# A change to a kernel

A Trainium2 kernel in Tile for eight cores. Each change is traced through the code before it is run; then its result is given, and at the end why.

## The inputs

From the reference program:

~~~python
kernel_name = 'mk_decoder_postln_d1_seqx_r4_93de76'
~~~

The reference program's inputs, by name, type and shape, before any split over the cores:

~~~text
x: bfloat16 [8, 256, 512]
ctx_2048: bfloat16 [8, 256, 512]
L0_attn_Wq: bfloat16 [512, 512]
L0_attn_Wk: bfloat16 [512, 512]
L0_attn_Wv: bfloat16 [512, 512]
L0_attn_Wo: bfloat16 [512, 512]
L0_attn_Wdown: bfloat16 [32, 32]
L0_attn_Wup: bfloat16 [32, 32]
L0_xattn_decay: bfloat16 [1, 16, 1]
L0_ffn_gate_cp: bfloat16 [8134]
L0_ffn_up_cp: bfloat16 [8134]
L0_ffn_down_cp: bfloat16 [8134]
~~~

## The kernel

This version passes the check below.

~~~python
import numpy as np
import ml_dtypes
import concourse.bass as bass
from concourse import mybir
BF = mybir.dt.bfloat16
F32 = mybir.dt.float32
AF = mybir.ActivationFunctionType
OP = mybir.AluOpType
AX = mybir.AxisListType
GROUPS = [list(range(8))]
NC_PTS = 8134
N_W = 1 << 20
STEP = (NC_PTS - 1) / (N_W - 1)
EPS = 1e-5
SC = 2.0 ** -30
RCLAMP = 1e24 * SC
VMAX = float(np.finfo(np.float32).max) / 512 * SC * SC
PAD = 2 + 3 * NC_PTS + 16
def input_shard_spec():
    return {
        "x": (("core_a", "core_b", "hbm"), None, None),
        "ctx_2048": (("core_a", "core_b", "hbm"), None, None),
        "L0_attn_Wq": (("core_a", "core_b"), "hbm"),
        "L0_attn_Wk": (("core_a", "core_b"), "hbm"),
        "L0_attn_Wv": (("core_a", "core_b"), "hbm"),
        "L0_attn_Wo": (("core_a", "core_b"), "hbm"),
    }
def _catmull(f):
    return np.stack([
        0.5 * (-f + 2 * f * f - f ** 3),
        0.5 * (2 - 5 * f * f + 3 * f ** 3),
        0.5 * (f + 4 * f * f - 3 * f ** 3),
        0.5 * (-f * f + f ** 3),
    ])
def _base(r):
    return 1016 * r + (5 * r) // 8 - 2
def _spline_tables():
    p = np.arange(128.0)
    s = (p - 63.5) / 64
    basis = np.stack([s ** 0, s, 2 * s ** 2 - 1, 4 * s ** 3 - 3 * s])
    pinv = np.linalg.pinv(basis.T)
    q = np.arange(8192)
    t0 = 128 * q * STEP
    i0 = np.minimum(np.floor(t0).astype(int), NC_PTS - 2)
    d = t0 - i0
    u = d[None, :] + STEP * p[:, None]
    c0 = np.einsum("kp,jpq->jkq", pinv, _catmull(u))
    c1 = np.einsum("kp,jpq->jkq", pinv, _catmull(u - 1))
    seg0 = np.zeros((5, 4, 8192))
    seg1 = np.zeros((5, 4, 8192))
    seg0[:4] = c0
    seg1[1:] = c1
    high = u >= 1
    first = (d + STEP * 64 < 1) | (i0 >= NC_PTS - 2)
    high[:, i0 >= NC_PTS - 2] = False
    a = np.where(first, seg0, seg1)
    b = np.where(first, seg1 - seg0, seg0 - seg1)
    mask = np.where(first[None], high, ~high)
    table = np.zeros((8, 2, 2, 4, 8, 512), np.float32)
    for r in range(8):
        for half in range(2):
            qq = 1024 * r + 512 * half + np.arange(512)
            t = np.arange(512)
            start = _base(r) + 127 * (4 * half + t // 128) + t % 128
            for o in range(5):
                c = i0[qq] - 1 + o
                live = (np.abs(a[o][:, qq]).sum(0) + np.abs(b[o][:, qq]).sum(0)) > 0
                c = np.clip(c, 0, NC_PTS - 1)
                j = c - start
                assert np.all((j[live] >= 0) & (j[live] < 8)), (r, half, o)
                for kind, co in ((0, a), (1, b)):
                    for k in range(4):
                        tt = t[live]
                        np.add.at(table[r, half, kind, k], (j[live], tt), co[o, k, qq][live])
    table = table.reshape(8, 128, 512)
    lhs = np.zeros((2, 2, 4, 8, 128), np.float32)
    lhs[:] = basis[None, None, :, None, :]
    lhs = lhs.reshape(128, 128).astype(ml_dtypes.bfloat16)
    mask = mask.astype(np.float32).reshape(128, 8, 1024).transpose(1, 0, 2)
    return table.astype(ml_dtypes.bfloat16), lhs, np.ascontiguousarray(mask).astype(np.uint8)
def kernel(tc, ins, outs):
    nc = tc.nc
    PE, DVE, ACT, POOL, SP = nc.tensor, nc.vector, nc.scalar, nc.gpsimd, nc.sync
    x_d = ins["x"]
    ctx_d = ins["ctx_2048"]
    out = outs[0]
    table, basis, mask = _spline_tables()
    bf = ml_dtypes.bfloat16
    tab_d = nc.inline_tensor(table, name="spl_table")
    mask_d = nc.inline_tensor(mask, name="spl_mask")
    cst = np.zeros((128, 452), np.float32)
    cst[:, :128] = np.eye(128)
    cst[:, 128:132] = np.kron(np.eye(4), np.ones((32, 1)))
    cst[:, 132:260] = basis.astype(np.float32)
    cst[:8, 260:324] = np.tile(np.eye(8), (1, 8))
    cst[:4, 324:452] = np.kron(np.eye(4), np.ones((1, 32)))
    cst_d = nc.inline_tensor(cst.astype(bf), name="consts")
    pad_d = nc.dram_tensor("cp_pad", [PAD], BF)
    scale = float(1.0 / np.sqrt(32.0))
    from contextlib import ExitStack
    with ExitStack() as top:
        sb = top.enter_context(tc.tile_pool(name="sb", bufs=1))
        psS = top.enter_context(tc.tile_pool(name="psS", bufs=3, space=bass.MemoryType.PSUM))
        psA = top.enter_context(tc.tile_pool(name="psA", bufs=2, space=bass.MemoryType.PSUM))
        def bank(shape, dt=F32):
            return psA.tile(shape, dt, name="a", tag="a")
        def two_banks(shape):
            return psS.tile(shape, F32, name="s", tag="s")
        def evac(eng, o, i):
            if eng is ACT:
                ACT.copy(out=o, in_=i)
            else:
                eng.tensor_copy(out=o, in_=i)
        allQK = sb.tile([128, 8, 2, 2, 128], BF, name="allQK")
        allVO = sb.tile([128, 8, 2, 2, 128], BF, name="allVO")
        allGU = [sb.tile([128, 8, 2, 4, 128], BF, name=f"allGU{h}") for h in range(2)]
        allD = sb.tile([128, 8, 1024], BF, name="allD")
        every = [sb.tile([128, 8, 512], BF, name=f"every{t}") for t in range(2)]
        cc = top.enter_context(tc.collective(
            replica_groups=GROUPS, sems=7,
            shared_outs=[allQK[:], allVO[:], allGU[0][:], allGU[1][:], allD[:], every[0][:], every[1][:]]))
        top.enter_context(tc.manual_schedule())
        wqk = sb.tile([128, 2, 256], BF, name="wqk")
        wvo = sb.tile([128, 2, 256], BF, name="wvo")
        c_sb = sb.tile([128, 452], BF, name="c_sb")
        wds = sb.tile([128, 32], BF, name="wds")
        wus = sb.tile([128, 32], BF, name="wus")
        x_sb = sb.tile([128, 2, 512], BF, name="x_sb")
        ctx_sb = sb.tile([128, 2, 512], BF, name="ctx_sb")
        spl_l = c_sb[:, 132:260]
        dec = sb.tile([4, 4], BF, name="dec")
        cps = [ins[n] for n in ("L0_ffn_gate_cp", "L0_ffn_up_cp", "L0_ffn_down_cp")]
        ident = c_sb[:, 0:128]
        def stacked(w):
            return bass.AP(w.tensor, w.offset, [[0, 4], [32, 32], [1, 32]])
        wd_d, wu_d = ins["L0_attn_Wdown"], ins["L0_attn_Wup"]
        POOL.dma_start(out=pad_d[0:2], in_=cps[0][0:2])
        POOL.dma_start(out=pad_d[2 + 3 * NC_PTS:], in_=cps[0][0:PAD - 2 - 3 * NC_PTS])
        pid = POOL.partition_id()
        pid_sp = SP.partition_id()
        tab = sb.tile([128, 512], BF, name="tab")
        msk = sb.tile([128, 1024], mybir.dt.uint8, name="msk")
        cpw = sb.tile([8, 3, 1024], BF, name="cpw")
        def windows(eng, p, m):
            src0 = pad_d[bass.ds(p * 1016 + (p * 5) // 8 + m * NC_PTS, 1)]
            eng.dma_start(out=cpw[:, m, :].rearrange("j (b s) -> j b s", b=8),
                          in_=bass.AP(src0.tensor, src0.offset, [[1, 8], [127, 8], [1, 128]]))
        def pad_copy(eng, m):
            eng.dma_start(out=pad_d[2 + m * NC_PTS:2 + (m + 1) * NC_PTS], in_=cps[m][:])
        pad_copy(SP, 0)
        ACT.dma_start(out=c_sb[:], in_=cst_d[:])
        pad_copy(SP, 1)
        pad_copy(ACT, 2)
        ACT.dma_start(out=wqk[:, 0], in_=ins["L0_attn_Wq"][:, :])
        ACT.dma_start(out=wds[:], in_=stacked(wd_d[:, :]))
        SP.dma_start(out=wqk[:, 1], in_=ins["L0_attn_Wk"][:, :])
        SP.dma_start(out=x_sb[:], in_=x_d[0].rearrange("(t p) d -> p t d", p=128))
        ACT.dma_start(out=wus[:], in_=stacked(wu_d[:, :]))
        POOL.dma_start(out=tab[:], in_=tab_d[bass.ds(pid, 1), :, :].rearrange("a p t -> (a p) t"))
        POOL.dma_start(out=msk[:], in_=mask_d[bass.ds(pid, 1), :, :].rearrange("a p t -> (a p) t"))
        windows(SP, pid_sp, 0)
        windows(SP, pid_sp, 1)
        ACT.dma_start(out=wvo[:, 0], in_=ins["L0_attn_Wv"][:, :])
        ACT.dma_start(out=wvo[:, 1], in_=ins["L0_attn_Wo"][:, :])
        with nc.allow_non_contiguous_dma(reason="16 elements"):
            ACT.dma_start(out=dec[:], in_=ins["L0_xattn_decay"].rearrange("a (c h) b -> h (a c b)", h=4))
        SP.dma_start(out=ctx_sb[:], in_=ctx_d[0].rearrange("(t p) d -> p t d", p=128))
        mhalf = sb.tile([128, 1], F32, name="mhalf")
        junk = sb.tile([128, 2], F32, name="junk")
        DVE.memset(mhalf[:], -0.5)
        ACT.activation(out=junk[:, 0:1], in_=mhalf[:], func=AF.Exp)
        ones = sb.tile([128, 128], BF, name="ones")
        DVE.memset(ones[:], 1.0)
        negm = sb.tile([128, 2, 4, 128], BF, name="negm")
        DVE.memset(negm[:], 0.0)
        v_aug = sb.tile([128, 2, 16, 33], BF, name="v_aug")
        DVE.memset(v_aug[:, :, :, 32:33], 1.0)
        def block_diag(src, name):
            o = sb.tile([128, 128], BF, name=name)
            DVE.tensor_tensor(out=o[:].rearrange("p (b r) -> p b r", b=4),
                              in0=src[:].rearrange("p (o r) -> p o r", o=1).to_broadcast([128, 4, 32]),
                              in1=c_sb[:, 128:132].rearrange("p (b o) -> p b o", o=1).to_broadcast([128, 4, 32]), op=OP.mult)
            return o
        def fold(w, rhs, dst, eng):
            pw = bank([128, 2, 2, 128])
            for c in range(2):
                for i in range(2):
                    PE.matmul(pw[:, c, i], lhsT=w[:, i, 128 * c:128 * c + 128], rhs=rhs[i], start=True, stop=True)
            evac(eng, dst[:], pw[:])
        bdq = block_diag(wds, "bdq")
        mineQK = sb.tile([128, 2, 2, 128], BF, name="mineQK")
        fold(wqk, (bdq[:], bdq[:]), mineQK, DVE)
        cc.remote_dma_broadcast_einops(allQK[:], mineQK[:], remote_sem=cc.sems[0], repeat="R p c i o -> S p R c i o")
        cc.wait_inc(cc.sems[0], 16, acquire=[allQK[:]])
        bdu = block_diag(wus, "bdu")
        bdv = sb.tile([128, 128], BF, name="bdv")
        bdqT = sb.tile([128, 128], BF, name="bdqT")
        pt = bank([128, 128], BF)
        PE.transpose(pt[:], bdq[:], ident)
        ACT.copy(out=bdqT[:], in_=pt[:])
        pt = bank([128, 128])
        PE.matmul(pt[:], lhsT=bdqT[:], rhs=bdu[:], start=True, stop=True)
        ACT.copy(out=bdv[:], in_=pt[:])
        mineVO = sb.tile([128, 2, 2, 128], BF, name="mineVO")
        fold(wvo, (bdv[:], ident), mineVO, ACT)
        cc.remote_dma_broadcast_einops(allVO[:], mineVO[:], remote_sem=cc.sems[1], repeat="R p c i o -> S p R c i o")
        cc.wait_inc(cc.sems[1], 16, acquire=[allVO[:]])
        def across(W, c, i):
            return W[:].rearrange("p (oc h) c i o -> p oc h c i o", h=2)[:, :, c // 2, c % 2, i]
        mineGU = sb.tile([128, 2, 2, 4, 128], BF, name="mineGU")
        mineD = sb.tile([128, 16, 64], BF, name="mineD")
        rep = c_sb[0:8, 260:324]
        prods = {}
        def spline_in(m):
            prods[m] = sb.tile([128, 512], BF, name="prod", bufs=3)
            pr = bank([128, 512])
            for h in range(2):
                PE.matmul(pr[64 * h:64 * h + 64], lhsT=rep, rhs=cpw[:, m, 512 * h:512 * h + 512], start=True, stop=True,
                          tile_position=(0, 64 * h), skip_group_check=True)
            DVE.tensor_tensor(out=prods[m][:], in0=pr[:], in1=tab[:], op=OP.mult)
        def spline(m, half):
            AB = two_banks([128, 2, 512])
            for kind in range(2):
                lo = 64 * half + 32 * kind
                PE.matmul(AB[:, kind], lhsT=spl_l[lo:lo + 32, :], rhs=prods[m][lo:lo + 32, :], start=True, stop=(kind == 1))
            tmp = sb.tile([128, 512], BF, name="spl_tmp", bufs=3)
            DVE.tensor_tensor(out=tmp[:], in0=AB[:, 1], in1=msk[:, 512 * half:512 * half + 512], op=OP.mult)
            PE.matmul(AB[:, 0], lhsT=ident, rhs=tmp[:], start=False, stop=True)
            if m < 2:
                ACT.copy(out=mineGU[:, half, m], in_=AB[:, 0].rearrange("p (i c) -> p c i", c=4))
            else:
                ACT.copy(out=mineD[:, :, 32 * half:32 * half + 32], in_=AB[:, 0].rearrange("p (i c) -> p c i", c=16))
        def send_gu(half):
            cc.remote_dma_broadcast_einops(allGU[half][:], mineGU[:, half], remote_sem=cc.sems[2 + half],
                                           repeat="R p m c i -> S p R m c i")
            cc.wait_inc(cc.sems[2 + half], 16, acquire=[allGU[half][:]])
        def send_d():
            cc.remote_dma_broadcast_einops(allD[:].rearrange("p r (c h) -> p r c h", c=16), mineD[:], remote_sem=cc.sems[4],
                                           repeat="R p c h -> S p R c h")
            cc.wait_inc(cc.sems[4], 16, acquire=[allD[:]])
        def transposed(src):
            pt = bank([128, 4, 256], BF)
            for t in range(2):
                for c in range(4):
                    PE.transpose(pt[:, c, 128 * t:128 * t + 128], src[:, t, 128 * c:128 * c + 128], ident)
            return pt
        xT = sb.tile([128, 4, 256], BF, name="xT")
        pt = transposed(x_sb)
        DVE.tensor_copy(out=xT[:, 0:2], in_=pt[:, 0:2])
        ACT.copy(out=xT[:, 2:4], in_=pt[:, 2:4])
        kv = sb.tile([128, 4, 256], F32, name="kv")
        rT = sb.tile([128, 4, 256], BF, name="rT")
        rC = sb.tile([128, 4, 256], BF, name="rC")
        r1 = sb.tile([128, 2, 512], F32, name="r1")
        decf = sb.tile([128, 4], F32, name="decf")
        def scan_in():
            pt = transposed(ctx_sb)
            ACT.activation(out=kv[:], in_=pt[:], func=AF.Square, scale=float(np.sqrt(SC)))
            pdec = bank([128, 4])
            PE.matmul(pdec[:], lhsT=c_sb[0:4, 324:452], rhs=dec[:], start=True, stop=True)
            DVE.tensor_copy(out=decf[:], in_=pdec[:])
        def scan(c):
            DVE.tensor_tensor_scan(out=rT[:, c], data0=decf[:, c:c + 1].to_broadcast([128, 256]), data1=kv[:, c], initial=0.0,
                                   op0=OP.mult, op1=OP.add)
        def scan_out():
            DVE.tensor_scalar(out=rC[:], in0=rT[:], scalar1=-RCLAMP, scalar2=RCLAMP, op0=OP.max, op1=OP.min)
            for t in range(2):
                pr = bank([128, 512], BF)
                for c in range(4):
                    PE.transpose(pr[:, 128 * c:128 * c + 128], rC[:, c, 128 * t:128 * t + 128], ident)
                ACT.activation(out=r1[:, t], in_=pr[:], func=AF.Copy, bias=SC)
        qk = sb.tile([128, 4, 2, 256], BF, name="qk")
        nmT = sb.tile([128, 2, 4, 128], BF, name="nmT")
        yN = sb.tile([128, 2, 512], BF, name="yN")
        yT = sb.tile([128, 4, 256], BF, name="yT")
        def proj(g, eng):
            pp = bank([128, 2, 256])
            for i in range(2):
                for c in range(4):
                    PE.matmul(pp[:, i], lhsT=allQK[:, 2 * g + c // 2, c % 2, i], rhs=xT[:, c, :],
                              start=(c == 0), stop=(c == 3))
            evac(eng, qk[:, g], pp[:])
        def vproj(t, eng):
            pv = bank([128, 512])
            for c in range(4):
                PE.matmul(pv[:].rearrange("p (r o) -> p r o", r=4), lhsT=xT[:, c, 128 * t:128 * t + 128],
                          rhs=across(allVO, c, 0), start=(c == 0), stop=(c == 3))
            evac(eng, v_aug[:, t, :, 0:32], pv[:].rearrange("p (h e) -> p h e", h=16))
        def scores_max(t, gp, hp):
            s = two_banks([128, 2, 2, 256])
            for j in range(2):
                for hl in range(2):
                    lo, g = 64 * hp + 32 * hl, 2 * gp + j
                    PE.matmul(s[:, hl, j], lhsT=qk[lo:lo + 32, g, 0, 128 * t:128 * t + 128], rhs=qk[lo:lo + 32, g, 1, :],
                              start=True, stop=True)
            nm = negm[:, t, 2 * gp:2 * gp + 2].rearrange("p j (h r) -> p h j r", h=4)[:, 2 * hp:2 * hp + 2, :, 0]
            DVE.tensor_reduce(out=nm, in_=s[:], axis=AX.X, op=OP.max, negate=True)
        def max_T(t, gp):
            pn = bank([128, 2, 128], BF)
            for j in range(2):
                PE.transpose(pn[:, j], negm[:, t, 2 * gp + j], ident)
            DVE.tensor_copy(out=nmT[:, t, 2 * gp:2 * gp + 2], in_=pn[:])
        Ps = {}
        ys = {}
        def probs(t, gp, hp):
            st = two_banks([128, 2, 2, 256])
            for j in range(2):
                for kt in range(2):
                    for hl in range(2):
                        lo, g = 64 * hp + 32 * hl, 2 * gp + j
                        PE.matmul(st[:, hl, j, 128 * kt:128 * kt + 128], lhsT=qk[lo:lo + 32, g, 1, 128 * kt:128 * kt + 128],
                                  rhs=qk[lo:lo + 32, g, 0, 128 * t:128 * t + 128], start=True, stop=False)
                    for hl in range(2):
                        lo, g = 64 * hp + 32 * hl, 2 * gp + j
                        PE.matmul(st[:, hl, j, 128 * kt:128 * kt + 128], lhsT=ones[lo:lo + 32, :], rhs=nmT[lo:lo + 32, t, g, :],
                                  start=False, stop=True)
            P = sb.tile([128, 2, 2, 256], BF, name="P", bufs=6)
            ACT.activation(out=P[:], in_=st[:], func=AF.Exp, scale=scale)
            Ps[t, gp, hp] = P
        def values(t, gp):
            y = ys[t, gp] = bank([128, 8, 33])
            for hp in range(2):
                for j in range(2):
                    for hl in range(2):
                        hh = 4 * j + 2 * hp + hl
                        for kt in range(2):
                            PE.matmul(y[:, hh], lhsT=Ps[t, gp, hp][:, hl, j, 128 * kt:128 * kt + 128], rhs=v_aug[:, kt, 8 * gp + hh, :],
                                      start=(kt == 0), stop=(kt == 1))
        def normalise(t, gp):
            y = ys[t, gp]
            rc = sb.tile([128, 8, 1], F32, name="rc", bufs=2)
            DVE.reciprocal(out=rc[:], in_=y[:, :, 32:33])
            DVE.tensor_tensor(out=yN[:, t, 256 * gp:256 * gp + 256].rearrange("p (h e) -> p h e", h=8), in0=y[:, :, 0:32],
                              in1=rc[:].to_broadcast([128, 8, 32]), op=OP.mult)
        def values_T(t, gp):
            py = bank([128, 2, 128], BF)
            for j in range(2):
                PE.transpose(py[:, j], yN[:, t, 256 * gp + 128 * j:256 * gp + 128 * j + 128], ident)
            ACT.copy(out=yT[:, 2 * gp:2 * gp + 2, 128 * t:128 * t + 128], in_=py[:])
        x2 = sb.tile([128, 2, 512], BF, name="x2")
        x2T = sb.tile([128, 2, 4, 128], BF, name="x2T")
        def ln_stats(src, name):
            st6 = sb.tile([128, 6], F32, name=name + "s6", bufs=2)
            mv = sb.tile([128, 2], F32, name=name + "mv", bufs=2)
            DVE.bn_stats(out=st6[:], in_=src)
            DVE.bn_aggr(out=mv[:], in_=st6[:])
            return mv
        def rsqrt(src, name):
            rs = sb.tile([128, 1], F32, name=name, bufs=2)
            POOL.tensor_tensor(out=rs[:], in0=src, in1=mhalf[:], op=OP.pow)
            return rs
        pos = {}
        def out_proj(t):
            po = pos[t] = bank([128, 512])
            PE.matmul(po[:], lhsT=ident, rhs=x_sb[:, t], start=True, stop=False)
            for g in range(4):
                PE.matmul(po[:].rearrange("p (r o) -> p r o", r=4), lhsT=yT[:, g, 128 * t:128 * t + 128],
                          rhs=across(allVO, g, 1), start=False, stop=(g == 3))
        def norm1(t):
            po = pos[t]
            mv1 = ln_stats(po[:], "l1")
            gt = sb.tile([128, 512], BF, name="gt", bufs=2)
            DVE.scalar_tensor_tensor(out=gt[:], in0=po[:], scalar=mv1[:, 0:1], in1=r1[:, t], op0=OP.subtract, op1=OP.mult)
            e1 = sb.tile([128, 4], F32, name="e1", bufs=2)
            DVE.tensor_scalar(out=e1[:, 0:1], in0=mv1[:, 1:2], scalar1=EPS, scalar2=EPS * SC * SC, op0=OP.add, op1=OP.mult)
            DVE.tensor_scalar(out=e1[:, 1:2], in0=mv1[:, 1:2], scalar1=EPS, scalar2=VMAX, op0=OP.add, op1=OP.mult)
            mv2 = ln_stats(gt[:], "l2")
            return gt, e1, mv2
        def norm2(t, gt, e1, mv2):
            DVE.tensor_tensor(out=e1[:, 2:3], in0=mv2[:, 1:2], in1=e1[:, 0:1], op=OP.add)
            rs = rsqrt(e1[:, 2:3], "rs2")
            DVE.tensor_tensor(out=e1[:, 3:4], in0=mv2[:, 1:2], in1=e1[:, 1:2], op=OP.is_le)
            return gt, e1, mv2, rs
        def norm2_end(t, gt, e1, mv2, rs):
            rm = sb.tile([128, 1], F32, name="rm", bufs=2)
            DVE.tensor_tensor(out=rm[:], in0=rs[:], in1=e1[:, 3:4], op=OP.mult)
            DVE.tensor_scalar(out=x2[:, t], in0=gt[:], scalar1=mv2[:, 0:1], scalar2=rm[:], op0=OP.subtract, op1=OP.mult)
        def x2_T(t):
            pt = bank([128, 4, 128], BF)
            for c in range(4):
                PE.transpose(pt[:, c], x2[:, t, 128 * c:128 * c + 128], ident)
            ACT.copy(out=x2T[:, t], in_=pt[:])
        inter = [sb.tile([128, 16, 128], BF, name=f"inter{t}") for t in range(2)]
        fin = [sb.tile([128, 512], BF, name=f"fin{t}") for t in range(2)]
        def gate_up(t, q4):
            gu = two_banks([128, 2, 4, 128])
            for j in range(4):
                r, half = (4 * q4 + j) % 8, q4 // 2
                for m in range(2):
                    for c in range(4):
                        PE.matmul(gu[:, m, j], lhsT=allGU[half][:, r, m, c], rhs=x2T[:, t, c, :], start=(c == 0), stop=(c == 3))
            si = sb.tile([128, 4, 128], BF, name="si", bufs=3)
            ACT.activation(out=si[:], in_=gu[:, 0], func=AF.Silu)
            DVE.tensor_tensor(out=inter[t][:, 4 * q4:4 * q4 + 4], in0=gu[:, 1], in1=si[:], op=OP.mult)
        def down(pd, t, q4):
            for k in range(4 * q4, 4 * q4 + 4):
                ic = 2 * (k % 8) + k // 8
                rhs = allD[:].rearrange("p r (c h) -> p r c h", c=16)[:, :, ic, :]
                PE.matmul(pd[:].rearrange("p (r h) -> p r h", r=8), lhsT=inter[t][:, k], rhs=rhs, start=False, stop=(k == 15))
        def start_down(t):
            pd = bank([128, 512])
            PE.matmul(pd[:], lhsT=ident, rhs=x2[:, t], start=True, stop=False)
            return pd
        def finish(t, pd):
            mv = ln_stats(pd[:], "l3")
            e3 = sb.tile([128, 1], F32, name="e3", bufs=2)
            DVE.tensor_scalar(out=e3[:], in0=mv[:, 1:2], scalar1=EPS, scalar2=None, op0=OP.add)
            rs = rsqrt(e3[:], "rs3")
            DVE.tensor_scalar(out=fin[t][:], in0=pd[:], scalar1=mv[:, 0:1], scalar2=rs[:], op0=OP.subtract, op1=OP.mult)
            cc.remote_dma_broadcast_einops(every[t][:], fin[t][:], remote_sem=cc.sems[5 + t], repeat="R p f -> S p R f")
            cc.wait_inc(cc.sems[5 + t], 16, acquire=[every[t][:]])
            SP.dma_start(out=out[:, 128 * t:128 * t + 128, :].rearrange("b p d -> p b d"), in_=every[t][:])
        pt = transposed(x_sb)
        DVE.tensor_copy(out=xT[:, 0:2], in_=pt[:, 0:2])
        ACT.copy(out=xT[:, 2:4], in_=pt[:, 2:4])
        for m in range(2):
            spline_in(m)
        for half in range(2):
            for m in range(2):
                spline(m, half)
            send_gu(half)
        windows(POOL, pid, 2)
        scan_in()
        steps = [(0, 0), (0, 1), (1, 0), (1, 1)]
        proj(0, DVE)
        proj(1, ACT)
        scores_max(0, 0, 0)
        scores_max(0, 0, 1)
        proj(2, ACT)
        proj(3, ACT)
        scan(0)
        max_T(0, 0)
        probs(0, 0, 0)
        scores_max(0, 1, 0)
        probs(0, 0, 1)
        scores_max(0, 1, 1)
        vproj(0, ACT)
        vproj(1, ACT)
        scan(1)
        max_T(0, 1)
        values(0, 0)
        normalise(0, 0)
        probs(0, 1, 0)
        scores_max(1, 0, 0)
        probs(0, 1, 1)
        values_T(0, 0)
        scan(2)
        scores_max(1, 0, 1)
        scan(3)
        scan_out()
        values(0, 1)
        normalise(0, 1)
        max_T(1, 0)
        values_T(0, 1)
        probs(1, 0, 0)
        out_proj(0)
        scores_max(1, 1, 0)
        probs(1, 0, 1)
        n = norm1(0)
        scores_max(1, 1, 1)
        n = norm2(0, *n)
        values(1, 0)
        normalise(1, 0)
        norm2_end(0, *n)
        max_T(1, 1)
        values_T(1, 0)
        x2_T(0)
        probs(1, 1, 0)
        probs(1, 1, 1)
        spline_in(2)
        for half in range(2):
            spline(2, half)
        send_d()
        ACT.activation(out=junk[:, 1:2], in_=mhalf[:], func=AF.Silu)
        gate_up(0, 0)
        values(1, 1)
        normalise(1, 1)
        values_T(1, 1)
        gate_up(0, 1)
        out_proj(1)
        n = norm1(1)
        n = norm2(1, *n)
        norm2_end(1, *n)
        gate_up(0, 2)
        gate_up(0, 3)
        pd = start_down(0)
        down(pd, 0, 0)
        x2_T(1)
        for q4 in range(1, 4):
            down(pd, 0, q4)
        gate_up(1, 0)
        finish(0, pd)
        gate_up(1, 1)
        pd = start_down(1)
        down(pd, 1, 0)
        gate_up(1, 2)
        down(pd, 1, 1)
        gate_up(1, 3)
        down(pd, 1, 2)
        down(pd, 1, 3)
        finish(1, pd)
~~~

## The check

Each version is built for the chip and then run in the instruction-level simulator with its race detector on. The run must end, and the outputs must be finite and agree with the reference within bounds. A version can fail by a data race, a semaphore race, a deadlock, NaN or inf, wrong values, a read of memory that it has not written, or a refusal by the build. The simulator fills memory that was never written with NaN and refuses most reads of bytes that still belong to an earlier tile. Tile gives a tile its slot at its first write; tiles of one tag take their slots in the order in which the code first writes them, while other ready work may be reordered; a deadlock over slots is found when the kernel is built. The race detector takes semaphore waits and drains, with what follows from them, as order. Queue order serves between TensorE's matmuls and transposes, except in the row-tile case below; on another engine it does not order a compute instruction's write after an earlier compute instruction's read, whatever the distance. It also counts as data races, when nothing orders them, two engines on one PSUM bank and 32-partition quadrant, reads included; two matmuls from different row tiles of one tiling mode into one bank and quadrant; and two Pool instructions in which different Q7 cores both read or both write the same 16 partitions, the cores being counted from each operand's start partition. A wait on an engine's compute instruction covers its earlier compute instructions. Most reads of SBUF or PSUM bytes last written under another tensor's name are refused, padding included.

## Change 1, to the kernel above

~~~diff
--- before.py
+++ after.py
@@ -15,7 +15,7 @@
 SC = 2.0 ** -30
 RCLAMP = 1e24 * SC
 VMAX = float(np.finfo(np.float32).max) / 512 * SC * SC
-PAD = 2 + 3 * NC_PTS + 16
+PAD = 16 + 3 * NC_PTS + 16
 def input_shard_spec():
     return {
         "x": (("core_a", "core_b", "hbm"), None, None),
@@ -134,37 +134,38 @@
         def stacked(w):
             return bass.AP(w.tensor, w.offset, [[0, 4], [32, 32], [1, 32]])
         wd_d, wu_d = ins["L0_attn_Wdown"], ins["L0_attn_Wup"]
-        POOL.dma_start(out=pad_d[0:2], in_=cps[0][0:2])
-        POOL.dma_start(out=pad_d[2 + 3 * NC_PTS:], in_=cps[0][0:PAD - 2 - 3 * NC_PTS])
-        pid = POOL.partition_id()
-        pid_sp = SP.partition_id()
+        edges = bass.AP(pad_d[:].tensor, 0, [[PAD - 16, 2], [1, 16]])
+        POOL.dma_start(out=edges, in_=bass.AP(cps[0][:].tensor, 0, [[0, 2], [1, 16]]))
         tab = sb.tile([128, 512], BF, name="tab")
         msk = sb.tile([128, 1024], mybir.dt.uint8, name="msk")
         cpw = sb.tile([8, 3, 1024], BF, name="cpw")
         def windows(eng, p, m):
-            src0 = pad_d[bass.ds(p * 1016 + (p * 5) // 8 + m * NC_PTS, 1)]
+            src0 = pad_d[bass.ds(p * 1016 + (p * 5) // 8 + (14 + m * NC_PTS), 1)]
             eng.dma_start(out=cpw[:, m, :].rearrange("j (b s) -> j b s", b=8),
                           in_=bass.AP(src0.tensor, src0.offset, [[1, 8], [127, 8], [1, 128]]))
         def pad_copy(eng, m):
-            eng.dma_start(out=pad_d[2 + m * NC_PTS:2 + (m + 1) * NC_PTS], in_=cps[m][:])
-        pad_copy(SP, 0)
-        ACT.dma_start(out=c_sb[:], in_=cst_d[:])
-        pad_copy(SP, 1)
-        pad_copy(ACT, 2)
-        ACT.dma_start(out=wqk[:, 0], in_=ins["L0_attn_Wq"][:, :])
+            eng.dma_start(out=pad_d[16 + m * NC_PTS:16 + (m + 1) * NC_PTS], in_=cps[m][:])
+        SP.dma_start(out=wqk[:, 0], in_=ins["L0_attn_Wq"][:, :])
         ACT.dma_start(out=wds[:], in_=stacked(wd_d[:, :]))
         SP.dma_start(out=wqk[:, 1], in_=ins["L0_attn_Wk"][:, :])
+        ACT.dma_start(out=c_sb[:], in_=cst_d[:])
+        pad_copy(SP, 0)
+        pad_copy(ACT, 1)
         SP.dma_start(out=x_sb[:], in_=x_d[0].rearrange("(t p) d -> p t d", p=128))
-        ACT.dma_start(out=wus[:], in_=stacked(wu_d[:, :]))
+        pad_copy(ACT, 2)
+        pid_sp = SP.partition_id()
+        ACT.dma_start(out=wvo[:, 0], in_=ins["L0_attn_Wv"][:, :])
+        SP.dma_start(out=wvo[:, 1], in_=ins["L0_attn_Wo"][:, :])
+        windows(SP, pid_sp, 0)
+        windows(SP, pid_sp, 1)
+        SP.dma_start(out=ctx_sb[:], in_=ctx_d[0].rearrange("(t p) d -> p t d", p=128))
+        POOL.dma_start(out=wus[:], in_=stacked(wu_d[:, :]))
+        pid = POOL.partition_id()
         POOL.dma_start(out=tab[:], in_=tab_d[bass.ds(pid, 1), :, :].rearrange("a p t -> (a p) t"))
         POOL.dma_start(out=msk[:], in_=mask_d[bass.ds(pid, 1), :, :].rearrange("a p t -> (a p) t"))
-        windows(SP, pid_sp, 0)
-        windows(SP, pid_sp, 1)
-        ACT.dma_start(out=wvo[:, 0], in_=ins["L0_attn_Wv"][:, :])
-        ACT.dma_start(out=wvo[:, 1], in_=ins["L0_attn_Wo"][:, :])
         with nc.allow_non_contiguous_dma(reason="16 elements"):
-            ACT.dma_start(out=dec[:], in_=ins["L0_xattn_decay"].rearrange("a (c h) b -> h (a c b)", h=4))
-        SP.dma_start(out=ctx_sb[:], in_=ctx_d[0].rearrange("(t p) d -> p t d", p=128))
+            SP.dma_start(out=dec[:], in_=ins["L0_xattn_decay"].rearrange("a (c h) b -> h (a c b)", h=4))
+        windows(SP, pid_sp, 2)
         mhalf = sb.tile([128, 1], F32, name="mhalf")
         junk = sb.tile([128, 2], F32, name="junk")
         DVE.memset(mhalf[:], -0.5)
@@ -192,19 +193,22 @@
         fold(wqk, (bdq[:], bdq[:]), mineQK, DVE)
         cc.remote_dma_broadcast_einops(allQK[:], mineQK[:], remote_sem=cc.sems[0], repeat="R p c i o -> S p R c i o")
         cc.wait_inc(cc.sems[0], 16, acquire=[allQK[:]])
-        bdu = block_diag(wus, "bdu")
+        mineVO = sb.tile([128, 2, 2, 128], BF, name="mineVO")
         bdv = sb.tile([128, 128], BF, name="bdv")
         bdqT = sb.tile([128, 128], BF, name="bdqT")
-        pt = bank([128, 128], BF)
-        PE.transpose(pt[:], bdq[:], ident)
-        ACT.copy(out=bdqT[:], in_=pt[:])
-        pt = bank([128, 128])
-        PE.matmul(pt[:], lhsT=bdqT[:], rhs=bdu[:], start=True, stop=True)
-        ACT.copy(out=bdv[:], in_=pt[:])
-        mineVO = sb.tile([128, 2, 2, 128], BF, name="mineVO")
-        fold(wvo, (bdv[:], ident), mineVO, ACT)
-        cc.remote_dma_broadcast_einops(allVO[:], mineVO[:], remote_sem=cc.sems[1], repeat="R p c i o -> S p R c i o")
-        cc.wait_inc(cc.sems[1], 16, acquire=[allVO[:]])
+        def up_1():
+            pt = bank([128, 128], BF)
+            PE.transpose(pt[:], bdq[:], ident)
+            ACT.copy(out=bdqT[:], in_=pt[:])
+        def up_2():
+            bdu = block_diag(wus, "bdu")
+            pt = bank([128, 128])
+            PE.matmul(pt[:], lhsT=bdqT[:], rhs=bdu[:], start=True, stop=True)
+            ACT.copy(out=bdv[:], in_=pt[:])
+        def send_vo():
+            fold(wvo, (bdv[:], ident), mineVO, ACT)
+            cc.remote_dma_broadcast_einops(allVO[:], mineVO[:], remote_sem=cc.sems[1], repeat="R p c i o -> S p R c i o")
+            cc.wait_inc(cc.sems[1], 16, acquire=[allVO[:]])
         def across(W, c, i):
             return W[:].rearrange("p (oc h) c i o -> p oc h c i o", h=2)[:, :, c // 2, c % 2, i]
         mineGU = sb.tile([128, 2, 2, 4, 128], BF, name="mineGU")
@@ -218,18 +222,31 @@
                 PE.matmul(pr[64 * h:64 * h + 64], lhsT=rep, rhs=cpw[:, m, 512 * h:512 * h + 512], start=True, stop=True,
                           tile_position=(0, 64 * h), skip_group_check=True)
             DVE.tensor_tensor(out=prods[m][:], in0=pr[:], in1=tab[:], op=OP.mult)
-        def spline(m, half):
-            AB = two_banks([128, 2, 512])
+        ABs = {}
+        def spline_1(m, half):
+            AB = ABs[m, half] = two_banks([128, 2, 512])
             for kind in range(2):
                 lo = 64 * half + 32 * kind
                 PE.matmul(AB[:, kind], lhsT=spl_l[lo:lo + 32, :], rhs=prods[m][lo:lo + 32, :], start=True, stop=(kind == 1))
+        def spline_2(m, half):
+            AB = ABs[m, half]
             tmp = sb.tile([128, 512], BF, name="spl_tmp", bufs=3)
             DVE.tensor_tensor(out=tmp[:], in0=AB[:, 1], in1=msk[:, 512 * half:512 * half + 512], op=OP.mult)
             PE.matmul(AB[:, 0], lhsT=ident, rhs=tmp[:], start=False, stop=True)
-            if m < 2:
-                ACT.copy(out=mineGU[:, half, m], in_=AB[:, 0].rearrange("p (i c) -> p c i", c=4))
-            else:
-                ACT.copy(out=mineD[:, :, 32 * half:32 * half + 32], in_=AB[:, 0].rearrange("p (i c) -> p c i", c=16))
+            ACT.copy(out=mineGU[:, half, m], in_=AB[:, 0].rearrange("p (i c) -> p c i", c=4))
+        def down_1(k):
+            half, lo = k // 2, 256 * (k % 2)
+            AB = ABs[2, k] = bank([128, 2, 256])
+            for kind in (1, 0):
+                row = 64 * half + 32 * kind
+                PE.matmul(AB[:, kind], lhsT=spl_l[row:row + 32, :], rhs=prods[2][row:row + 32, lo:lo + 256],
+                          start=True, stop=(kind == 1))
+        def down_2(k):
+            AB = ABs[2, k]
+            tmp = sb.tile([128, 256], BF, name="spl_tmp", bufs=3)
+            DVE.tensor_tensor(out=tmp[:], in0=AB[:, 1], in1=msk[:, 256 * k:256 * k + 256], op=OP.mult)
+            PE.matmul(AB[:, 0], lhsT=ident, rhs=tmp[:], start=False, stop=True)
+            ACT.copy(out=mineD[:, :, 16 * k:16 * k + 16], in_=AB[:, 0].rearrange("p (i c) -> p c i", c=16))
         def send_gu(half):
             cc.remote_dma_broadcast_einops(allGU[half][:], mineGU[:, half], remote_sem=cc.sems[2 + half],
                                            repeat="R p m c i -> S p R m c i")
@@ -245,9 +262,6 @@
                     PE.transpose(pt[:, c, 128 * t:128 * t + 128], src[:, t, 128 * c:128 * c + 128], ident)
             return pt
         xT = sb.tile([128, 4, 256], BF, name="xT")
-        pt = transposed(x_sb)
-        DVE.tensor_copy(out=xT[:, 0:2], in_=pt[:, 0:2])
-        ACT.copy(out=xT[:, 2:4], in_=pt[:, 2:4])
         kv = sb.tile([128, 4, 256], F32, name="kv")
         rT = sb.tile([128, 4, 256], BF, name="rT")
         rC = sb.tile([128, 4, 256], BF, name="rC")
@@ -262,8 +276,9 @@
         def scan(c):
             DVE.tensor_tensor_scan(out=rT[:, c], data0=decf[:, c:c + 1].to_broadcast([128, 256]), data1=kv[:, c], initial=0.0,
                                    op0=OP.mult, op1=OP.add)
+        def clamp():
+            DVE.tensor_scalar(out=rC[:], in0=rT[:], scalar1=-RCLAMP, scalar2=RCLAMP, op0=OP.max, op1=OP.min)
         def scan_out():
-            DVE.tensor_scalar(out=rC[:], in0=rT[:], scalar1=-RCLAMP, scalar2=RCLAMP, op0=OP.max, op1=OP.min)
             for t in range(2):
                 pr = bank([128, 512], BF)
                 for c in range(4):
@@ -410,78 +425,89 @@
             cc.remote_dma_broadcast_einops(every[t][:], fin[t][:], remote_sem=cc.sems[5 + t], repeat="R p f -> S p R f")
             cc.wait_inc(cc.sems[5 + t], 16, acquire=[every[t][:]])
             SP.dma_start(out=out[:, 128 * t:128 * t + 128, :].rearrange("b p d -> p b d"), in_=every[t][:])
+        up_1()
         pt = transposed(x_sb)
         DVE.tensor_copy(out=xT[:, 0:2], in_=pt[:, 0:2])
         ACT.copy(out=xT[:, 2:4], in_=pt[:, 2:4])
-        for m in range(2):
-            spline_in(m)
-        for half in range(2):
-            for m in range(2):
-                spline(m, half)
-            send_gu(half)
-        windows(POOL, pid, 2)
+        up_2()
+        send_vo()
+        spline_in(0)
+        spline_in(1)
+        spline_1(0, 0)
+        spline_1(1, 0)
+        spline_2(0, 0)
+        spline_1(0, 1)
+        spline_2(1, 0)
+        send_gu(0)
+        spline_1(1, 1)
+        spline_2(0, 1)
         scan_in()
-        steps = [(0, 0), (0, 1), (1, 0), (1, 1)]
-        proj(0, DVE)
-        proj(1, ACT)
+        spline_2(1, 1)
+        send_gu(1)
+        scan(0)
+        scan(1)
+        proj(0, ACT)
+        proj(1, DVE)
         scores_max(0, 0, 0)
         scores_max(0, 0, 1)
         proj(2, ACT)
         proj(3, ACT)
-        scan(0)
+        vproj(0, ACT)
         max_T(0, 0)
         probs(0, 0, 0)
         scores_max(0, 1, 0)
         probs(0, 0, 1)
+        vproj(1, ACT)
+        scan(2)
         scores_max(0, 1, 1)
-        vproj(0, ACT)
-        vproj(1, ACT)
-        scan(1)
-        max_T(0, 1)
+        spline_in(2)
         values(0, 0)
         normalise(0, 0)
+        max_T(0, 1)
         probs(0, 1, 0)
         scores_max(1, 0, 0)
+        scan(3)
+        clamp()
         probs(0, 1, 1)
         values_T(0, 0)
-        scan(2)
+        down_1(0)
         scores_max(1, 0, 1)
-        scan(3)
+        down_2(0)
         scan_out()
         values(0, 1)
         normalise(0, 1)
         max_T(1, 0)
+        probs(1, 0, 0)
+        scores_max(1, 1, 0)
         values_T(0, 1)
-        probs(1, 0, 0)
+        probs(1, 0, 1)
         out_proj(0)
-        scores_max(1, 1, 0)
-        probs(1, 0, 1)
-        n = norm1(0)
+        n0 = norm1(0)
+        n0 = norm2(0, *n0)
         scores_max(1, 1, 1)
-        n = norm2(0, *n)
+        norm2_end(0, *n0)
         values(1, 0)
         normalise(1, 0)
-        norm2_end(0, *n)
+        x2_T(0)
         max_T(1, 1)
-        values_T(1, 0)
-        x2_T(0)
         probs(1, 1, 0)
         probs(1, 1, 1)
-        spline_in(2)
-        for half in range(2):
-            spline(2, half)
+        values_T(1, 0)
+        for k in range(1, 4):
+            down_1(k)
+            down_2(k)
         send_d()
         ACT.activation(out=junk[:, 1:2], in_=mhalf[:], func=AF.Silu)
         gate_up(0, 0)
         values(1, 1)
         normalise(1, 1)
+        gate_up(0, 1)
         values_T(1, 1)
-        gate_up(0, 1)
         out_proj(1)
-        n = norm1(1)
-        n = norm2(1, *n)
-        norm2_end(1, *n)
+        n1 = norm1(1)
+        n1 = norm2(1, *n1)
         gate_up(0, 2)
+        norm2_end(1, *n1)
         gate_up(0, 3)
         pd = start_down(0)
         down(pd, 0, 0)
~~~

### Trace

1. Hunks in order.
 - `PAD` becomes 16 + 3·8134 + 16 = 24434.
 - The load block has one `edges` DMA, a window offset of 14, pad copies at 16 + m·NC_PTS, other queues for several loads, and `windows(SP, pid_sp, 2)` moved up.
 - The VO fold is split into `up_1`, `up_2`, `send_vo`.
 - `spline` is split into `spline_1` and `spline_2` (tag "s", two banks), and for m = 2 into `down_1` and `down_2` (tag "a", one bank, tile [128, 2, 256]).
 - The first of two copies of the `xT` build is dropped.
 - `clamp` is split out of `scan_out`.
 - The main sequence is reordered.

2. Does the new pad cover every window? `edges` has rows at 0 and PAD − 16 = 24418, of 16 elements each. The copies fill 16..8149, 8150..16283 and 16284..24417. So 0..24433 is written with no gap.
 - First window, p = 0, m = 0: starts at 14 and needs curve index −2, which is pad position 16 − 2 = 14. It agrees with `_base(0) = -2`.
 - Middle window, p = 3, m = 1: 3048 + 1 + 14 + 8134 = 11197. Curve index `_base(3)` = 3047 sits at 16 + 8134 + 3047 = 11197.
 - Last window, p = 7, m = 2: 7112 + 4 + 14 + 16268 = 23398. The farthest element is 7 + 127·7 + 127 = 1023 further, at 24421, below 24434.
 The source of `edges` has step 0. The Trainium skill's page on DMA lets a source repeat, and the destination names each element once. Bounds and values are right.

3. Are the windows ordered after the pad writes, now that the queues differ? `windows(SP, pid_sp, 0)` is written after `edges`, `pad_copy(SP, 0)`, `pad_copy(ACT, 1)` and `pad_copy(ACT, 2)`. The dependencies on `pad_d` are traced from these accesses in code order, and the semaphores follow from them. The third window now also comes after all of these writers. `cpw[:, 2]` is written by that DMA before `spline_in(2)` reads it.

4. Other loads. `wus` goes through POOL as a plain DMA, and its only reader, `block_diag(wus, "bdu")`, sits in `up_2`, called later. `dec` stays inside the non-contiguous allowance. `wvo[:, 1]` goes through SP, before `send_vo` folds it. `pid` is obtained before `tab` and `msk` use it. `c_sb` is loaded before `block_diag` reads it.

5. `up_1`, `up_2`, `send_vo`: `bdqT` is written in `up_1`, read in `up_2`; `bdv` is written in `up_2`, read by `fold`. Each "a" bank is evacuated before two further ones are needed. `xT` is built once by the surviving copy, before `proj(0, ACT)`.

6. Slots of tag "s" (3): `spline_1(0, 0)`, `spline_1(1, 0)`, then `spline_2(0, 0)`, then `spline_1(0, 1)` takes the third. `spline_1(1, 1)` needs the slot of (0, 0), whose last reader, the ACT copy in `spline_2(0, 0)`, waits on nothing later. No cycle there. In `spline_1` each kind has 512 fp32 columns, so 2 KiB, one bank each: for half 0, kind 0 from rows 0..31 into one bank, kind 1 from rows 32..63 into another. The two matmuls of one call, from different rows, never share a bank.

7. Now `down_1`, with k = 0: `half` = 0, `lo` = 0. `AB = ABs[2, k] = bank([128, 2, 256])` is 2·256·4 = 2048 bytes, exactly one bank for both kinds. First trip, kind 1: `row = 64 * half + 32 * kind` = 32, so `lhsT=spl_l[32:64, :]`, output `AB[:, 1]`, bytes 1024..2047, 128 partitions. Second trip, kind 0: row = 0, `lhsT=spl_l[0:32, :]`, output `AB[:, 0]`, bytes 0..1023 of the same bank.

8. Does the second `start=True` spoil the first result? It clears the bits of the bank, not the data, and kind 1 is already complete as a sum. The later `PE.matmul(AB[:, 0], lhsT=ident, ...start=False` finds the bits of columns 0..255 set by kind 0, and adds. The loop order `(1, 0)` serves just this, so the accumulation is sound.

9. Does anything separate the two matmuls in time? Both have K = 32; one starts at SBUF partition 32, the other at partition 0. They are row tiles (32, 0) and (0, 0) of one tiling mode, both writing all four quadrants of one bank. The Trainium skill's page on PSUM says that different row tiles cannot access one bank at the same time, that software has to keep them apart, and that such writes raise the collision error from 4 fp32 columns up; here there are 256. Nothing stands between the two matmuls: no wait, no drain, and kind 0 reads nothing that kind 1 makes. The check's own terms take queue order between TensorE instructions except across row tiles. This suspicion stays open and becomes a data race.

10. The other trips: k = 1, rows 32 and 0 again; k = 2, `half` = 1, rows 96 and 64; k = 3, the same. All four calls have the pair in one bank. By contrast `scores_max` and `probs` put `hl`, which picks the row tile, in the bank-selecting dimension: `s[:, hl, j]` is 2·256·4 = 2048 bytes per `hl`. There row tiles keep separate banks.

11. Indices of `down_2`: mask columns 256·k equal 512·half + 256·(k % 2). The output `mineD[:, :, 16 * k:16 * k + 16]` takes 256 = 16·16. DVE's read of `AB[:, 1]` follows both PE writes in code order within one tensor, so the bank tracking serialises it. Values would be right.

12. Rest of the sequence: `clamp()` comes after `scan(3)` and before `scan_out`. `spline_in(2)` precedes `down_1(0)`. `pos[0]` is held in an "a" bank from `out_proj(0)` until `norm1(0)` has read it, directly after. `down_1(0)` holds one bank until `down_2(0)`, with only a tag "s" user between. No slot deadlock is visible.

13. Weighing: the loads, the windows, the slots and the indices close. The fault is the pair of matmuls in `down_1`, which share a bank across row tiles on every schedule, since they are adjacent on one queue with nothing to order them. The build has no visible reason to refuse. The forecast is a data race at `down_1(0)`, reported as PSUM writes from two row tiles.

Verdict before the run: it fails with a data race (chance of passing: 5 in 100).

### Result

The version failed with a data race.

~~~text
concourse.bass_interp.WorkerRaceCondition: Worker process crashed during simulation: 1 (exit code 1), 2 (exit code 1), 3 (exit code 1), 4 (exit code 1), 5 (exit code 1), 6 (exit code 1), 7 (exit code 1), 8 (exit code 1)
Worker 1 raised bass_rust.PsumBankConflict: PSUM bank conflict (core 0): PE WRITE(a_473) and the earlier PE WRITE(a_473) both use PSUM bank 7, partitions 0-31, and nothing orders them: the earlier instruction is PE instruction #384 and engine PE is only synchronized with PE instructions through #306. PSUM collision: two Tensor Engine matmuls from different row tiles (stationary operands at SBUF partitions 32 and 0, tiling mode 32x128) write the same PSUM bank quadrant (partitions 0-127 and 0-127) without ordering. The PE array runs different row tiles of one tiling mode concurrently; on trn2 t [cut]
Prior Instruction I-474 :  PE Matmult out=[dt.float32@a_473_set+256:[[512, 128], [1, 256]]] in=[dt.bfloat16@prod_394_set+16384:[[512, 32], [1, 256]], dt.bfloat16@c_sb_117_set+14596:[[452, 32], [1, 128]]] start_tensor_calc=True stop_tensor_calc=True tile_size=(32, 128) tile_position=(32, 0) ldweights=False  layer=timed_kernel
Current Instruction I-475 :  PE Matmult out=[dt.float32@a_473_set:[[512, 128], [1, 256]]] in=[dt.bfloat16@prod_394_set:[[512, 32], [1, 256]], dt.bfloat16@c_sb_117_set+132:[[452, 32], [1, 128]]] start_tensor_calc=True stop_tensor_calc=False tile_size=(32, 128) tile_position=(0, 0) ldweights=False  layer=timed_kernel
Prior Instruction Traceback:
File "kernel.py", line 473, in kernel
down_1(0)
File "kernel.py", line 242, in down_1
PE.matmul(AB[:, kind], lhsT=spl_l[row:row + 32, :], rhs=prods[2][row:row + 32, lo:lo + 256],
~~~

## Trying a fix

Step 9 found it. I-474 is kind 1 of `down_1(0)` (stationary partition 32, offset 256 in `a_473`); I-475 is kind 0 (partition 0, offset 0). Both use bank 7. The message's explanation is cut. Each kind needs its own bank; tag "a" has two.

~~~diff
--- before.py
+++ after.py
@@ -237,15 +237,15 @@
         def down_1(k):
             half, lo = k // 2, 256 * (k % 2)
-            AB = ABs[2, k] = bank([128, 2, 256])
-            for kind in (1, 0):
+            AB = ABs[2, k] = [bank([128, 256]) for kind in range(2)]
+            for kind in range(2):
                 row = 64 * half + 32 * kind
-                PE.matmul(AB[:, kind], lhsT=spl_l[row:row + 32, :], rhs=prods[2][row:row + 32, lo:lo + 256],
+                PE.matmul(AB[kind][:], lhsT=spl_l[row:row + 32, :], rhs=prods[2][row:row + 32, lo:lo + 256],
                           start=True, stop=(kind == 1))
         def down_2(k):
             AB = ABs[2, k]
             tmp = sb.tile([128, 256], BF, name="spl_tmp", bufs=3)
-            DVE.tensor_tensor(out=tmp[:], in0=AB[:, 1], in1=msk[:, 256 * k:256 * k + 256], op=OP.mult)
-            PE.matmul(AB[:, 0], lhsT=ident, rhs=tmp[:], start=False, stop=True)
-            ACT.copy(out=mineD[:, :, 16 * k:16 * k + 16], in_=AB[:, 0].rearrange("p (i c) -> p c i", c=16))
+            DVE.tensor_tensor(out=tmp[:], in0=AB[1][:], in1=msk[:, 256 * k:256 * k + 256], op=OP.mult)
+            PE.matmul(AB[0][:], lhsT=ident, rhs=tmp[:], start=False, stop=True)
+            ACT.copy(out=mineD[:, :, 16 * k:16 * k + 16], in_=AB[0][:].rearrange("p (i c) -> p c i", c=16))
         def send_gu(half):
             cc.remote_dma_broadcast_einops(allGU[half][:], mineGU[:, half], remote_sem=cc.sems[2 + half],
~~~

Two live tiles never share a bank, so the row tiles part at all four calls. Kind 0 now goes first, so DVE's wait on kind 1 also covers it before the identity matmul adds. PSUM stays at 3·2 + 2 = 8 banks. Both "a" slots are held from `down_1` to `down_2`, with only a tag "s" user between, so no slot cycle appears. The remaining risk is a fault later in the reordered sequence that the early stop hid. Chance of passing: 88 in 100.

The patched version passed the check.

The run confirms that a bank for each kind removes the race and that no later fault was hidden; the patched version was not run on a chip. The patch cures the fault and keeps the split, the tag and the new sequence. It gives up the packing into one bank: both "a" slots are held until `down_2` is done with them. The swap to `range(2)` was not run alone, so its need is not proven.

## Why change 1 failed

The rule that decides it stands in the check, the message and the Trainium skill's PSUM page: queue order does not keep different row tiles of one mode apart in one bank and quadrant. The earlier kernel was protected by `two_banks([128, 2, 512])`, which gives each kind its own bank.

The hazard exists on a chip too: that page reports error 1004 measured from 4 fp32 columns per matmul upward, and here there are 256. This kernel on a chip was not run.

The trace in hindsight. The forecast was right. Step 9 decided it, on the sizes and rows that step 7 worked out, and the message confirms both tiles, the mode and the missing order. Step 8 goes too far where it calls kind 1 already complete and the accumulation sound: both take for granted the order between the two matmuls that step 9 finds missing. Its account of the written-bits would hold if the two were ordered; with separate banks in the patched version the question no longer arises. Steps 3 and 12 hold: the patched version leaves the loads and the sequence alone and passes, even with one more "a" slot held in `down_1`.

To carry over. When a change packs matmul outputs that had separate PSUM banks into one bank, compare the start partitions of their stationary operands: different row tiles of one tiling mode writing the same quadrants need a wait or an explicit drain, separate banks or a common row tile, because TensorE queue order does not serve there.
